# A change to a kernel

A Trainium2 kernel in Tile for eight cores. Each change is traced through the code before it is run; then its result is given, and at the end why.

## The inputs

From the reference program:

~~~python
kernel_name = 'mk_macaron_d1_jaxref_r8_542a7a'
_drawn_inputs = setup_float32
def setup_float32(seed: int=0):
    np.random.seed(seed)
    _w = jnp.asarray
    def _L0_attn_setup():
        import jax, jax.numpy as jnp
        import numpy as np
        B, L, D, H = (4, 128, 128, 16)
        HD = D // H
        MAX_LEN = 128
        SCALE = HD ** 0.5
        def _rel_idx(seq_len):
            r = jnp.arange(seq_len)
            dist = r[None, :] - r[:, None]
            return jnp.clip(dist, -MAX_LEN, MAX_LEN) + MAX_LEN
        key = jax.random.key(0)
        ks = jax.random.split(key, 7)
        sd = 1.0 / np.sqrt(D)
        x = jax.random.normal(ks[0], (B, L, D), dtype=jnp.float32)
        Wq = jax.random.normal(ks[1], (D, D), dtype=jnp.float32) * sd
        Wk = jax.random.normal(ks[2], (D, D), dtype=jnp.float32) * sd
        Wv = jax.random.normal(ks[3], (D, D), dtype=jnp.float32) * sd
        Wo = jax.random.normal(ks[4], (D, D), dtype=jnp.float32) * sd
        pek = jax.random.normal(ks[5], (2 * MAX_LEN + 1, HD), dtype=jnp.float32) / np.sqrt(HD)
        pev = jax.random.normal(ks[6], (2 * MAX_LEN + 1, HD), dtype=jnp.float32) / np.sqrt(HD)
        return {'x': x, 'Wq': Wq, 'Wk': Wk, 'Wv': Wv, 'Wo': Wo, 'pek': pek, 'pev': pev}
    _L0_attn_in = _L0_attn_setup()
    def _L0_ffn_setup():
        import jax, jax.numpy as jnp
        import numpy as np
        B, S, D = (4, 512, 128)
        DD = 4 * D
        N_EXPERTS = 8
        CAPACITY = 1.0
        LN_EPS = 1e-05
        key = jax.random.key(0)
        ks = jax.random.split(key, 8)
        s1 = 1.0 / np.sqrt(D)
        s2 = 1.0 / np.sqrt(DD)
        return {'x': jax.random.normal(ks[0], (B, S, D), jnp.float32), 'gate_w': jax.random.normal(ks[1], (N_EXPERTS, D), jnp.float32) * 0.02, 'ln_w': jnp.ones((D,), jnp.float32), 'ln_b': jnp.zeros((D,), jnp.float32), 'fc1s': jax.random.normal(ks[2], (N_EXPERTS, DD, D), jnp.float32) * s1, 'b1s': jax.random.normal(ks[3], (N_EXPERTS, DD), jnp.float32) * s1, 'fc2s': jax.random.normal(ks[4], (N_EXPERTS, D, DD), jnp.float32) * s2, 'b2s': jax.random.normal(ks[5], (N_EXPERTS, D), jnp.float32) * s2}
    _L0_ffn_in = _L0_ffn_setup()
    _d = {'L0_attn_x': _L0_attn_in['x'], 'L0_attn_Wq': _L0_attn_in['Wq'], 'L0_attn_Wk': _L0_attn_in['Wk'], 'L0_attn_Wv': _L0_attn_in['Wv'], 'L0_attn_Wo': _L0_attn_in['Wo'], 'L0_attn_pek': _L0_attn_in['pek'], 'L0_attn_pev': _L0_attn_in['pev'], 'L0_ffn_gate_w': _L0_ffn_in['gate_w'], 'L0_ffn_ln_w': _L0_ffn_in['ln_w'], 'L0_ffn_ln_b': _L0_ffn_in['ln_b'], 'L0_ffn_fc1s': _L0_ffn_in['fc1s'], 'L0_ffn_b1s': _L0_ffn_in['b1s'], 'L0_ffn_fc2s': _L0_ffn_in['fc2s'], 'L0_ffn_b2s': _L0_ffn_in['b2s']}
    _x0 = _d['L0_attn_x']
    _d['L0_attn_x'] = jax.random.normal(jax.random.fold_in(jax.random.key(0), 1), (16, 256, 128), dtype=_x0.dtype)
    del _x0
    return _d
def setup_float32(seed=0):
    import zlib
    import numpy as np
    out = dict(_drawn_inputs(seed))
    spreads = {'L0_ffn_ln_w': (1.0, 0.6), 'L0_ffn_ln_b': (0.0, 0.8)}
    factors = {'L0_ffn_b1s': 8.0, 'L0_ffn_b2s': 8.0}
    for name, (base, spread) in spreads.items():
        noise = np.random.default_rng([zlib.crc32(name.encode()), seed]).standard_normal(out[name].shape)
        drawn = base * np.exp(spread * noise) if base else spread * noise
        out[name] = jnp.asarray(drawn.astype(out[name].dtype))
    for name, factor in factors.items():
        out[name] = (out[name] * factor).astype(out[name].dtype)
    return out
def setup_inputs():
    return {k: jnp.asarray(v).astype(jnp.bfloat16) for k, v in setup_float32(0).items()}
~~~

## The kernel

This version passes the check below. Parts that the changes do not touch are left out, as marked.

~~~python
import numpy as np
import concourse.bass as bass
from concourse import mybir
F32 = mybir.dt.float32
F16 = mybir.dt.float16
BF = mybir.dt.bfloat16
ACT = mybir.ActivationFunctionType
ALU = mybir.AluOpType
AX = mybir.AxisListType
GROUPS = [list(range(8))]
EPS = 1e-5
ROUNDS = 6
# ... lines 13 to 23 left out
def bcast(ap, dim, n):
    return ap.unsqueeze(dim).broadcast_to(list(ap.shape[:dim]) + [n] + list(ap.shape[dim:]))
def setup(k):
    nc, tc, cst, stg, ps, ins = k.nc, k.tc, k.cst, k.stg, k.ps, k.ins
    k.x_sb = cst.tile([128, 4, 128], BF, name="x_sb")
    fc1n = stg.tile([128, 4, 128], BF, name="fc1n")
    fc2n = stg.tile([128, 512], BF, name="fc2n")
    gln = stg.tile([10, 128], BF, name="gln")
    b1n = stg.tile([8, 512], BF, name="b1n")
    b2n = stg.tile([8, 128], BF, name="b2n")
    wn = {n: stg.tile([128, 128], BF, name="n" + n) for n in ("Wq", "Wk", "Wv", "Wo")}
    ekn = stg.tile([128, 3, 2, 64], BF, name="ekn")
    k.pvn = pvn = stg.tile([128, 2048], BF, name="pvn")
# ... lines 37 to 43 left out
    nc.sync.dma_start(out=b2n[:], in_=ins["L0_ffn_b2s"][:, :])
    for n in ("Wq", "Wk", "Wv", "Wo"):
        nc.sync.dma_start(out=wn[n][:], in_=ins["L0_attn_" + n][:, :])
# ... lines 47 to 51 left out
    k.idb = cst.tile([128, 128], BF, name="idb")
    nc.gpsimd.memset(k.idb[:], 0.0)
    nc.gpsimd.affine_select(k.idb[:], k.idb[:], pattern=[[-1, 128]], compare_op=ALU.not_equal, fill=1.0, base=0, channel_multiplier=1)
    k.idf = cst.tile([128, 128], F32, name="idf")
    nc.gpsimd.memset(k.idf[:], 0.0)
    nc.gpsimd.affine_select(k.idf[:], k.idf[:], pattern=[[-1, 128]], compare_op=ALU.not_equal, fill=1.0, base=0, channel_multiplier=1)
# ... lines 58 to 63 left out
    k.hmr = stg.tile([128, 16], F32, name="hmr")
# ... lines 65 to 67 left out
    jint = stg.tile([128, 1], mybir.dt.int32, name="jint")
# ... lines 69 to 73 left out
    ones = stg.tile([128, 128], BF, name="ones")
# ... lines 75 to 77 left out
    warm = stg.tile([1, 1], F32, name="warm")
    k.warm = warm
    nc.scalar.activation(warm[:], k.ones1[0:1, 0:1], ACT.Exp)
    xTp = ps.tile([128, 4, 128], BF, name="xTp", tag="mid")
    for i in range(4):
        nc.tensor.transpose(xTp[:, i, :], k.x_sb[:, i, :], k.idb[:])
    k.xT0 = cst.tile([128, 4, 128], BF, name="xT0")
    nc.scalar.copy(k.xT0[:], xTp[:])
    w1 = stg.tile([128, 512], BF, name="w1")
    w2 = stg.tile([128, 512], BF, name="w2")
    t1 = ps.tile([128, 4, 128], BF, name="t1", tag="mid")
    for a in range(4):
        nc.tensor.transpose(t1[:, a, :], fc1n[:, a, :], k.idb[:])
    nc.scalar.copy(w1[:], t1[:].rearrange("p a f -> p (a f)"))
# ... lines 92 to 95 left out
    def gate_consts():
        tg = ps.tile([128, 10], BF, name="tg", tag="sm")
        nc.tensor.transpose(tg[:], gln[:], k.idb[0:10, 0:10])
        nc.vector.tensor_copy(k.gwB[:], tg[:, 0:8])
        nc.vector.tensor_copy(gl[:], tg[:])
        gs = ps.tile([128, 8], F32, name="gs", tag="sm")
# ... lines 102 to 104 left out
    def send1():
        cc, s1 = k.cc, k.sems.pop(0)
        i1 = cc.remote_dma_broadcast_einops(k.W1[:], w1[:], remote_sem=s1, repeat="R p f -> S p R f")
        cc.wait_inc(s1, i1, acquire=[k.W1[:]])
    k.send1 = send1
    def send2():
        t2 = ps.tile([128, 4, 128], BF, name="t2", tag="mid")
        f2 = fc2n[:].rearrange("d (p a) -> d a p", a=4)
        for a in range(4):
            nc.tensor.transpose(t2[:, a, :], f2[:, a, :], k.idb[:])
        nc.scalar.copy(w2[:], t2[:].rearrange("p a f -> p (a f)"))
        cc, s2 = k.cc, k.sems.pop(0)
        i2 = cc.remote_dma_broadcast_einops(k.W2[:], w2[:], remote_sem=s2, repeat="R p f -> S p R f")
        cc.wait_inc(s2, i2, acquire=[k.W2[:]])
    k.send2 = send2
    def tables():
# ... lines 121 to 123 left out
        jf = stg.tile([128, 1], F32, name="jf")
        nc.vector.tensor_copy(jf[:], jint[:])
        k.jst = cst.tile([128, ROUNDS], F32, name="jst")
        for r in range(ROUNDS):
            nc.vector.tensor_scalar(k.jst[:, r:r + 1], jf[:], float(WAYS) ** -(r + 1), None, op0=ALU.mult)
    k.tables = tables
    def biases():
        k.b1T = cst.tile([128, 4, 8], F32, name="b1T")
        tb1 = ps.tile([128, 4, 8], BF, name="tb1", tag="mid")
        b1v = b1n[:].rearrange("e (p a) -> e a p", a=4)
        for a in range(4):
            nc.tensor.transpose(tb1[:, a, :], b1v[:, a, :], k.idb[0:8, 0:8])
        nc.vector.tensor_copy(k.b1T[:], tb1[:])
    k.biases = biases
    def tps(dst, src, rows, cols, tag="sm"):
# ... lines 139 to 162 stand in the diff
        mr = stg.tile([128, 8], F32, name="mr")
        nc.vector.tensor_reduce(mr[:], k.hmr[:].rearrange("p (c m) -> p m c", m=8), axis=AX.X, op=ALU.max)
        k.mrev = cst.tile([128, 64], F32, name="mrev")
        nc.vector.tensor_copy(k.mrev[:].rearrange("p (q r) -> p q r", r=8), bcast(mr[:], 1, 8))
        k.bm = cst.tile([128, 2], F32, name="bm")
        nc.vector.tensor_reduce(k.bm[:], hm.rearrange("p (r b s) -> p b r s", b=2, s=2), axis=AX.XY, op=ALU.max)
        rbm = stg.tile([128, 8], F32, name="rbm")
        nc.vector.tensor_reduce(rbm[:], hm.rearrange("p (c s) -> p c s", s=2), axis=AX.X, op=ALU.max)
        hs = stg.tile([128, 16], F32, name="hs")
        nc.vector.tensor_reduce(hs[:], k.idf[:].rearrange("p (c h) -> p h c", h=16), axis=AX.X, op=ALU.max)
        k.SelZ = cst.tile([128, 8, 16, 8], BF, name="SelZ")
        k.WqR = cst.tile([128, 16, 8, 8], BF, name="WqR")
        nc.gpsimd.tensor_copy(k.WqR[:], bcast(k.WqT.rearrange("p (h d) -> p h d", d=8), 2, 8))
        hsb = stg.tile([128, 16, 8], BF, name="hsb")
        nc.gpsimd.tensor_copy(hsb[:], bcast(hs[:], 2, 8))
        k.hsb, k.rbm = hsb, rbm
    k.consts_m = consts_m
    def consts_z():
        nc.gpsimd.tensor_tensor(k.SelZ[:].rearrange("p c h d -> p c (h d)"), bcast(k.hsb[:].rearrange("p h d -> p (h d)"), 1, 8), bcast(k.rbm[:], 2, 128), op=ALU.mult)
    k.consts_z = consts_z
    def consts_b(after):
        nc.vector.tensor_copy(pvn[0:1, 0:1], after)
# ... lines 185 to 196 stand in the diff
    k.consts_p = consts_p
    def consts_c():
        k.EK = cst.tile([128, 384], BF, name="EK")
        t = ps.tile([128, 3, 128], BF, name="tek", tag="sm")
        for t_ in range(3):
            nc.tensor.transpose(t[:, t_, :], ekn[:, t_].rearrange("p c d -> p (c d)"), k.idb[:])
        nc.vector.tensor_copy(k.EK[:], t[:].rearrange("p t c -> p (t c)"))
    k.consts_c = consts_c
    k.WoZ = cst.tile([128, 8, 128], BF, name="WoZ")
    def consts_d(dq=0):
        t = ps.tile([128, 4, 128], BF, name="tz", tag="sm")
        for j in range(4):
            nc.tensor.transpose(t[:, j, :], k.wor[:, 4 * dq + j].rearrange("o c h -> o (c h)"), k.idb[:])
# ... lines 210 to 212 left out
def warm(k, n, tag="big"):
    t = k.ps.tile([128, 512], F32, name="warm", tag=tag)
    for _ in range(n):
        k.nc.tensor.matmul(t[:], lhsT=k.idb[:], rhs=k.xT0[:].rearrange("p i t -> p (i t)"), start=True, stop=True, skip_group_check=True)
def stats(k, x, two):
# ... lines 218 to 227 left out
    if two:
        nc.vector.scalar_tensor_tensor(ve[:, 1], ve[:, 0], EPS, mv[:, :, 1], op0=ALU.mult, op1=ALU.add)
# ... lines 230 to 234 left out
def ffn(k, x, xs, xT, xout, first):
    nc, tc, wk, ps = k.nc, k.tc, k.wk, k.ps
    mv, rs = stats(k, xs, True)
    if not first:
        k.nc.scalar.copy(x[:], xs[:])
    if first:
        k.send1()
        k.gate_consts()
    lg = ps.tile([128, 4, 8], F32, name="lg", tag="sm")
    for i in range(4):
        nc.tensor.matmul(lg[:, i, :], lhsT=xT[:, i, :], rhs=k.gwB[:] if first else k.gwT, start=True, stop=True)
    mg = wk.tile([128, 4, 8], F32, name="mg", tag="mg")
    warm(k, 3 if first else 6)
    nc.vector.tensor_tensor(mg[:], bcast(mv[:, :, 0], 2, 8), bcast(k.gsum[:], 1, 4), op=ALU.mult)
    nc.vector.tensor_tensor(mg[:], lg[:], mg[:], op=ALU.subtract)
    mx = wk.tile([128, 4], F32, name="mx", tag="mx")
    nc.vector.tensor_reduce(mx[:], mg[:], axis=AX.X, op=ALU.max)
    ex = wk.tile([128, 4, 8], F32, name="ex", tag="ex")
    nc.vector.tensor_tensor(ex[:], mg[:], bcast(mx[:], 2, 8), op=ALU.subtract)
    if first:
        k.biases()
        k.send2()
        warm(k, 3)
        k.tables()
    ab = wk.tile([128, 3, 4], F32, name="ab", tag="ab")
    nc.vector.scalar_tensor_tensor(ab[:, 2], mv[:, :, 0], -1.0, rs[:, 1], op0=ALU.mult, op1=ALU.mult)
    yn = wk.tile([128, 4, 128], BF, name="yn", tag="yn")
    tpy = ps.tile([128, 512], BF, name="tpy", tag="mid")
    for i in range(4):
        if i % 2 == 0:
            nc.vector.tensor_scalar(yn[:, i, :], x[:, i, :], mv[:, i, 0:1], rs[:, 1, i:i + 1], op0=ALU.subtract, op1=ALU.mult)
        else:
            nc.scalar.activation(yn[:, i, :], x[:, i, :], ACT.Identity, scale=rs[:, 1, i:i + 1], bias=ab[:, 2, i:i + 1])
    for i in (0, 2, 1, 3):
# ... lines 269 to 276 stand in the diff
    sm = wk.tile([128, 4], F32, name="sm_", tag="sm_")
    nc.vector.tensor_reduce(sm[:], ex[:], axis=AX.X, op=ALU.add)
    nc.vector.reciprocal(sm[:], sm[:])
    p = wk.tile([128, 8, 4], F32, name="p", tag="p")
    nc.vector.tensor_tensor(p[:], ex[:].rearrange("p i e -> p e i"), bcast(sm[:], 1, 8), op=ALU.mult)
    sr = wk.tile([128, 512], F32, name="sr", tag="sr")
    cn = wk.tile([128, ROUNDS], F16, name="cn", tag="cn")
    n = wk.tile([128, ROUNDS], F32, name="n", tag="n")
    ljs = wk.tile([128, ROUNDS], F32, name="ljs", tag="ljs")
    w = wk.tile([128, 8, 4], F32, name="w", tag="w")
    wT = wk.tile([32, 128], BF, name="wT", tag="wT")
# ... lines 288 to 295 left out
    def count(r):
        step = float(WAYS) ** -(r + 1)
        c = ps.tile([128, 16], F32, name="c", tag="sm")
# ... lines 299 to 301 left out
        if r + 1 < ROUNDS:
            nc.vector.tensor_scalar(th[:, r + 1:r + 2], n[:, r:r + 1], step, ljs[:, r:r + 1], op0=ALU.mult, op1=ALU.add)
        nc.vector.tensor_scalar(lo[:, r + 1:r + 2], n[:, r:r + 1], step, lo[:, r:r + 1], op0=ALU.mult, op1=ALU.add)
        if r + 1 < ROUNDS:
            compare(r + 1)
        else:
            inc = cc.remote_dma_broadcast_einops(tr[:], lo[0:1, ROUNDS:ROUNDS + 1], remote_sem=st, repeat="R p c -> S p (R c)")
            cc.wait_inc(st, inc, acquire=[tr[:]])
    def weigh():
        tb = ps.tile([128, 8], F32, name="tb", tag="sm")
        nc.tensor.matmul(tb[:], lhsT=k.ones1[:], rhs=tr[:], start=True, stop=True)
        nc.vector.tensor_tensor(w[:], p[:], bcast(tb[:], 2, 4), op=ALU.is_ge)
        nc.vector.tensor_tensor(w[:], w[:], p[:], op=ALU.mult)
    def weigh_t():
        wTp = ps.tile([32, 128], F32, name="wTp", tag="sm")
        nc.tensor.transpose(wTp[:], w[:].rearrange("p e i -> p (e i)"), k.idf[:])
        nc.vector.tensor_copy(wT[:], wTp[:])
    oe = wk.tile([128, 8, 4, 128], BF, name="oe", tag="oe")
    os = wk.tile([128, 8, 4, 128], BF, name="os", tag="os")
    wb = [bcast(w[:, e, :], 2, 128) for e in range(8)]
# ... lines 322 to 338 stand in the diff
            o[e] = ps.tile([128, 4, 128], F32, name="o", tag="mid")[:]
        for j in range(2):
            a = 2 * f + j
# ... lines 342 to 348 stand in the diff
    nc.tensor.transpose(pTp[:], p[:].rearrange("p e i -> p (e i)"), k.idf[:])
    pT = wk.tile([32, 128], F32, name="pT", tag="pT")
    nc.vector.tensor_copy(pT[:], pTp[:])
    rcv, tr = k.rcv.pop(0), k.tr.pop(0)
    cc, sa, st = k.cc, k.sems.pop(0), k.sems.pop(0)
    inc = cc.remote_dma_broadcast_einops(rcv[:, :], pT[:], remote_sem=sa, rearrange="R (S a) t -> S R (a t)", sizes={"a": 4})
    cc.wait_inc(sa, inc, acquire=[rcv[:, :]])
    nc.vector.tensor_scalar(ab[:, 0], rs[:, 0], 0.5, 1.0, op0=ALU.mult, op1=ALU.add)
    nc.vector.scalar_tensor_tensor(ab[:, 1], mv[:, :, 0], -0.5, rs[:, 0], op0=ALU.mult, op1=ALU.mult)
    lo = wk.tile([128, ROUNDS + 1], F32, name="lo", tag="lo")
# ... lines 359 to 362 left out
    for i in range(4):
        nc.gpsimd.tensor_scalar(base[:, i, :], x[:, i, :], ab[:, 0, i:i + 1], ab[:, 1, i:i + 1], op0=ALU.mult, op1=ALU.add)
    if first:
        k.consts_b(pT[0:1, 0:1])
    up(1)
    warm(k, 4, "sm")
    for u in range(16):
# ... lines 370 to 372 left out
        for ev in at.get(u, ()):
            if ev == "s":
                spread()
            elif ev == "w":
                weigh()
                for e in range(5):
                    (nc.gpsimd if e < 3 else nc.vector).tensor_tensor(os[:, e], oe[:, e], wb[e], op=ALU.mult)
            elif ev == "t":
                weigh_t()
            elif isinstance(ev, str):
# ... lines 383 to 388 stand in the diff
            nc.vector.tensor_copy(oe[:, e], o[e])
        if u == 13:
            nc.vector.tensor_tensor(os[:, 6], o[6], wb[6], op=ALU.mult)
    for e in (5,):
        for i in range(4):
# ... lines 394 to 403 stand in the diff
    av = acc[:].rearrange("p (i d) -> p i d", i=4)
    for t in range(2):
        nc.vector.scalar_tensor_tensor(xout[:, 2 * t:2 * t + 2], av[:, 2 * t:2 * t + 2], 0.5, base[:, 2 * t:2 * t + 2], op0=ALU.mult, op1=ALU.add)
def attention(k, x, x2T):
    nc, wk, ps = k.nc, k.wk, k.ps
    mv, rs = stats(k, x, False)
    x1p = ps.tile([128, 4, 128], F32, name="x1p", tag="sm")
# ... lines 411 to 416 stand in the diff
    xb = wk.tile([128, 4, 128], BF, name="xb", tag="yn")
    for i in range(4):
        if i % 2 == 0:
# ... lines 420 to 433 stand in the diff
    KT = wk.tile([128, 2, 256], BF, name="KT", tag="KT")
    for f in range(2):
        nc.tensor.matmul(qp[:, f, :], lhsT=k.WqT, rhs=xh[:, f], start=True, stop=True)
    nc.scalar.copy(QT[:, 0], qp[:, 0])
    QX = wk.tile([128, 256, 2, 8], BF, name="QX", tag="QX")
    xu = xT[:].rearrange("d (b u q) -> d u q b", b=2, u=4)
    gq = {}
    def qx_mm(u):
        if u == 0:
            t = ps.tile([128, 8, 64, 2], F32, name="gq", tag="big")
            gq[u] = [t[:, 0:4], t[:, 4:8]]
        else:
            gq[u] = [ps.tile([128, 4, 64, 2], F32, name="gq", tag="mid")[:] for _ in range(2)]
        for h in range(8):
            for c in range(2):
                nc.tensor.matmul(gq[u][h // 4][64 * c:64 * c + 64, h % 4], lhsT=k.WqR[:, 8 * c + h].rearrange("p r d -> p (r d)"), rhs=xu[:, u],
                                 start=True, stop=True, skip_group_check=True, tile_position=(0, 64 * c))
    def qx(u, hh):
        dst = QX[:, 64 * u:64 * u + 64, :, 4 * hh:4 * hh + 4].rearrange("p q b h -> p h q b")
        nc.vector.tensor_tensor(dst, gq[u][hh], bcast(bcast(k.mrev[:], 1, 4), 3, 2), op=ALU.mult)
    QH = k.QH[:].rearrange("p (f h b q) -> p f h b q", f=2, h=8, b=2)
    def head(f, h, eng):
# ... lines 456 to 461 stand in the diff
    kp = ps.tile([128, 2, 256], F32, name="kp", tag="sm")
    for f in range(2):
        nc.tensor.matmul(kp[:, f, :], lhsT=k.WkT, rhs=xh[:, f], start=True, stop=True)
    qx_mm(1)
    for h in range(4):
        head(0, h, "a")
    head(0, 4, "v")
    head(0, 5, "v")
    head(0, 6, "v")
    head(0, 7, "v")
# ... lines 472 to 477 stand in the diff
        for kt in range(half + 1):
            P[half, kt] = wk.tile([128, 128, 32], BF, name="P%d%d" % (half, kt), tag="P", bufs=3)
    units = [(u, kt, t) for u in range(4) for kt in reversed(range(u // 2 + 1)) for t in range(2)]
    Ss = {}
    def scores(n):
        u, kt, t = units[n]
        q0 = 64 * u + 32 * t
        Ss[n] = S = ps.tile([128, 2, 512], F32, name="S", tag="big")
        Sc = S[:].rearrange("p c (q b h) -> p c b q h", b=2, h=8)
        for b in range(2):
            for c in range(2):
                nc.tensor.matmul(Sc[:, c, b], lhsT=KTv[64 * c:64 * c + 64, kt, b],
                                 rhs=QH[64 * c:64 * c + 64, u // 2, :, b, q0 % 128:q0 % 128 + 32].rearrange("p h q -> p q h"),
                                 start=(b == 0), stop=False, skip_group_check=True, tile_position=(64 * c, 0))
        for j in range(4):
            q = q0 + 8 * j
            w0 = 128 * kt - q + 255
            for c in range(2):
                nc.tensor.matmul(S[:, c, 128 * j:128 * j + 128], lhsT=k.EK[64 * c:64 * c + 64, w0:w0 + 128],
                                 rhs=QX[64 * c:64 * c + 64, q:q + 8].rearrange("p q b h -> p (q b h)"), start=False, stop=True,
                                 skip_group_check=True, tile_position=(64 * c, 0))
    def exps(n):
        u, kt, t = units[n]
        half = u // 2
        qh = 64 * (u % 2) + 32 * t
        Pt = P[half, kt][:, qh:qh + 32, :]
        nc.scalar.activation(Pt.rearrange("p q (b c h) -> p c (q b) h", b=2, c=2), Ss[n][:].rearrange("p c (x h) -> p c x h", h=8), ACT.Exp, scale=float(8.0 ** -0.5))
        if kt == half:
            nc.gpsimd.affine_select(Pt, Pt, pattern=[[1, 32], [0, 32]], compare_op=ALU.is_ge, fill=0.0, base=qh, channel_multiplier=-1)
    OT = wk.tile([128, 2, 256], BF, name="OT", tag="OT")
    Rl = wk.tile([128, 8, 2, 64], BF, name="Rl", tag="Rl")
    rrm = wk.tile([128, 2, 64], F32, name="rrm", tag="rrm")
    rr = wk.tile([128, 64], F32, name="rr", tag="rr")
    rh = wk.tile([128, 2, 64], BF, name="rh", tag="rh")
    R, O, rcs = {}, {}, {}
    def relv(u, a, kts=None):
        half = u // 2
        kts = range(half, -1, -1) if kts is None else kts
        if (u, a) not in R:
            R[u, a] = ps.tile([128, 8, 33], F32, name="R", tag="mid")
        for j in range(8):
            q4 = 16 * u + 8 * a + j
            q1 = q4 % 32
# ... lines 521 to 541 stand in the diff
        for kt in (range(half, -1, -1) if kts is None else kts):
            for b in bs:
                for h in range(4):
# ... lines 545 to 551 stand in the diff
                for t in range(2):
                    nc.tensor.matmul(rc[:, b, :, r], lhsT=k.SelZ[:, 2 * r + b].rearrange("p h d -> p (h d)"), rhs=rh[:, t, 32 * half:32 * half + 32],
# ... lines 554 to 559 stand in the diff
        for t in range(4):
            nc.tensor.matmul(vp[:, t, :], lhsT=xT[:, 128 * t:128 * t + 128], rhs=k.WvT, start=True, stop=True)
        vv = vp[:].rearrange("p t (g h d) -> p t g h d", g=4, h=4)
        V4 = k.V1[:].rearrange("p t (g h) m -> p t g h m", h=4)
# ... lines 564 to 582 stand in the diff
    for f in after[1]:
        f()
    for n in range(12):
        exps(n)
        if n == 10:
            relv(3, 0, [0])
        if n + 2 < 12:
            scores(n + 2)
            for f in after.get(n + 2, ()):
                f()
    relv(3, 1, [0])
    def check():
        ok = wk.tile([128, 2, 64], BF, name="ok", tag="ok")
        oks = wk.tile([128, 2], F32, name="oks", tag="oks")
# ... lines 597 to 603 stand in the diff
    okp = ps.tile([1, 2], F32, name="okp", tag="big")
    nc.tensor.matmul(okp[:], lhsT=k.onesf[:], rhs=oks[:], start=True, stop=True)
# ... lines 606 to 613 stand in the diff
    for r in range(4):
        nc.tensor.matmul(yv[r].rearrange("p (b q) -> p b q", b=2), lhsT=k.WoT, rhs=OTv[:, r], start=True, stop=False, skip_group_check=True)
    for d in range(8):
        for r in range(4):
            nc.tensor.matmul(yv[r], lhsT=k.WoZ[32 * r:32 * r + 32, d, :], rhs=Rl[32 * r:32 * r + 32, d].rearrange("p b q -> p (b q)"),
                             start=False, stop=(d == 7), skip_group_check=True, tile_position=(32 * r, 0))
    xo = ps.tile([128, 4, 128], F32, name="xo", tag="sm")
    for rp in range(2):
        nc.vector.tensor_tensor(x2T[:, 2 * rp:2 * rp + 2, :], ys[rp][:, :, 0:128], x1T[:, 2 * rp:2 * rp + 2, :], op=ALU.add)
# ... lines 623 to 629 stand in the diff
    sk = nc.dram_tensor("sl_s", [2, 128, 512], F32)
    pk = nc.dram_tensor("sl_p", [2, 128, 512], BF)
    ska, pka = sk[:, :, :], pk[:, :, :]
    bad = nc.values_load(k.flag[:], min_val=0, max_val=2)
    with tc.If(bad > 0):
        zero = wk.tile([128, 512], BF, name="zero", tag="zero")
        nc.vector.memset(zero[:], 0.0)
# ... lines 637 to 643 stand in the diff
            nc.sync.dma_start(out=qkv[t].rearrange("(b p) q -> p b q", b=2), in_=sb[:])
# ... lines 645 to 658 stand in the diff
                rl = wk.tile([128, 512], F32, name="rl", tag="rl")
                nc.vector.memset(rl[:, 256:512], 0.0)
                nc.vector.tensor_copy(rl[:, 0:256], S[:, 0])
                nc.sync.dma_start(out=sk[f], in_=rl[:])
                sc = wk.tile([128, 256], F32, name="sc", tag="sc")
                nc.sync.dma_start(out=sc[:], in_=bass.AP(tensor=ska.tensor, offset=ska.offset + 65536 * f + 255 - 128 * f, ap=[[511, 128], [1, 256]]))
                nc.vector.tensor_tensor(sc[:], sc[:], S[:, 1], op=ALU.add)
                nc.gpsimd.affine_select(sc[:], sc[:], pattern=[[-1, 256]], compare_op=ALU.is_ge, fill=-1e37, base=128 * f, channel_multiplier=1)
                mx = wk.tile([128, 4], F32, name="mx2", tag="mx2")
                nc.vector.tensor_reduce(mx[:, 0:1], sc[:], axis=AX.X, op=ALU.max)
                nc.vector.tensor_scalar(sc[:], sc[:], mx[:, 0:1], None, op0=ALU.subtract)
                p = wk.tile([128, 256], F32, name="p2", tag="p2")
                nc.scalar.activation(p[:], sc[:], ACT.Exp, scale=float(8.0 ** -0.5), accum_out=mx[:, 1:2])
                nc.vector.reciprocal(mx[:, 2:3], mx[:, 1:2])
                pb = wk.tile([128, 256], BF, name="pb", tag="pb")
                nc.vector.tensor_scalar(pb[:], p[:], mx[:, 2:3], None, op0=ALU.mult)
# ... lines 675 to 687 stand in the diff
            nc.sync.dma_start(out=oT[bass.ds(i * 8, 8), :], in_=os[:])
        ot = wk.tile([128, 2, 256], BF, name="ot", tag="ot")
        nc.sync.dma_start(out=ot[:], in_=oT[:, :].rearrange("(b p) q -> p b q", b=2))
        nc.vector.tensor_copy(OT[:, :, 0:128], ot[:, :, 0:128])
# ... lines 692 to 698 stand in the diff
    k.nc, k.tc, k.ins = nc, tc, ins
    with (
        tc.tile_pool(name="cst", bufs=1) as cst,
        tc.tile_pool(name="stg", bufs=1) as stg,
        tc.tile_pool(name="wk", bufs=1) as wk,
        tc.tile_pool(name="ps", bufs=2, space=bass.MemoryType.PSUM) as ps,
    ):
        k.cst, k.stg, k.wk, k.ps = cst, stg, wk, ps
        k.W1 = cst.tile([128, 8, 512], BF, name="W1")
        k.W2 = cst.tile([128, 8, 512], BF, name="W2")
        k.rcv = [nc.dram_tensor("rcv%d" % t, [8, 512], F32) for t in range(2)]
        k.tr = [cst.tile([1, 8], F32, name="tr%d" % t) for t in range(2)]
        every = [cst.tile([128, 8, 256], BF, name="every%d" % t) for t in range(2)]
        x1 = cst.tile([128, 4, 128], F32, name="x1")
        x2 = cst.tile([128, 4, 128], F32, name="x2")
        x2T = cst.tile([128, 4, 128], F32, name="x2T")
        x3 = cst.tile([128, 4, 128], BF, name="x3")
        k.QH = cst.tile([128, 4096], BF, name="QH")
        outsb = [k.W1[:], k.W2[:], every[0][:], every[1][:]] + [t[:, :] for t in k.rcv + k.tr]
# ... lines 718 to 724 stand in the diff
            k.cc, k.sems = cc, list(cc.sems)
            setup(k)
            ffn(k, k.x_sb, k.x_sb, k.xT0, x1, True)
            if STAGE >= 2:
                xo = attention(k, x1, x2T)
                if STAGE == 2:
                    nc.scalar.copy(x2[:], xo[:])
            if STAGE >= 3:
                ffn(k, x2, xo, x2T, x3, False)
            else:
                nc.vector.tensor_copy(x3[:], (x1 if STAGE == 1 else x2)[:])
            sf = k.sems[-2:]
            for t in range(2):
                inc = cc.remote_dma_broadcast_einops(every[t][:], x3[:, 2 * t:2 * t + 2].rearrange("p t d -> p (t d)"), remote_sem=sf[t], repeat="R p f -> S p R f")
# ... lines 739 to 744 left out
~~~

## The check

Each version is built for the chip and then run in the instruction-level simulator with its race detector on. The run must end, and the outputs must be finite and agree with the reference within bounds. A version can fail by a data race, a semaphore race, a deadlock, NaN or inf, wrong values, a read of memory that it has not written, or a refusal by the build. The simulator fills memory that was never written with NaN and refuses most reads of bytes that still belong to an earlier tile. Tile gives a tile its slot at its first write; tiles of one tag take their slots in the order in which the code first writes them, while other ready work may be reordered; a deadlock over slots is found when the kernel is built.

## Change 1, to the kernel above

~~~diff
--- before.py
+++ after.py
@@ -139,24 +139,26 @@
         t = ps.tile([cols, rows], BF, name="tp", tag=tag)
         nc.tensor.transpose(t[:], src, k.idb[0:rows, 0:rows])
         nc.vector.tensor_copy(dst, t[:])
+    k.im = stg.tile([32, 4], F32, name="im")
+    k.rep = stg.tile([8, 32], BF, name="rep")
+    def consts_x():
+        nc.vector.tensor_reduce(k.im[:], k.idf[0:32, 0:32].rearrange("p (e i) -> p i e", i=4), axis=AX.X, op=ALU.max)
+        nc.vector.tensor_copy(k.rep[:].rearrange("p (e i) -> p e i", i=4), bcast(k.idf[0:8, 0:8], 2, 4))
+    k.consts_x = consts_x
     def consts_a():
-        im = stg.tile([32, 4], F32, name="im")
-        nc.vector.tensor_reduce(im[:], k.idf[0:32, 0:32].rearrange("p (e i) -> p i e", i=4), axis=AX.X, op=ALU.max)
         b2p = ps.tile([32, 128], F32, name="b2p", tag="sm")
-        rep = stg.tile([8, 32], BF, name="rep")
-        nc.vector.tensor_copy(rep[:].rearrange("p (e i) -> p e i", i=4), bcast(k.idf[0:8, 0:8], 2, 4))
-        nc.tensor.matmul(b2p[:], lhsT=rep[:], rhs=b2n[:], start=True, stop=True)
+        nc.tensor.matmul(b2p[:], lhsT=k.rep[:], rhs=b2n[:], start=True, stop=True)
         k.b2x = cst.tile([32, 4, 128], BF, name="b2x")
-        nc.vector.tensor_tensor(k.b2x[:], bcast(b2p[:], 1, 4), bcast(im[:], 2, 128), op=ALU.mult)
+        nc.vector.tensor_tensor(k.b2x[:], bcast(b2p[:], 1, 4), bcast(k.im[:], 2, 128), op=ALU.mult)
     k.consts_a = consts_a
     def qkvo():
         k.WT = cst.tile([128, 4, 128], BF, name="WT")
         t = ps.tile([128, 4, 128], BF, name="tw", tag="sm")
         for j, n in enumerate(("Wq", "Wk", "Wv", "Wo")):
             nc.tensor.transpose(t[:, j, :], wn[n][:], k.idb[:])
-        nc.scalar.copy(k.WT[:], t[:])
+        nc.vector.tensor_copy(k.WT[:], t[:])
         k.WqT, k.WkT, k.WvT, k.WoT = [k.WT[:, j, :] for j in range(4)]
-    k.qkvo = qkvo
+    k.consts_q = qkvo
     def consts_m():
         k.mcol = cst.tile([128, 8], F32, name="mcol")
         nc.vector.tensor_reduce(k.mcol[:], hm.rearrange("p (c m) -> p m c", m=8), axis=AX.X, op=ALU.max)
@@ -185,12 +187,12 @@
         for c in range(2):
             nc.sync.dma_start(out=ekn[:, :, c, :], in_=bass.AP(tensor=ta.tensor, offset=ta.offset, ap=[[8, 128], [1024, 3], [1, 64]]))
         nc.sync.dma_start(out=pvn[:], in_=bass.AP(tensor=ta.tensor, offset=ta.offset + 391 * 8 + 56, ap=[[8, 128], [1, 2048]]))
+        k.wor = stg.tile([128, 8, 8, 16], BF, name="wor")
+        nc.gpsimd.tensor_copy(k.wor[:], bcast(wn["Wo"][:].rearrange("o (h d) -> o d h", d=8), 2, 8))
         k.PVS = cst.tile([128, 64, 33], BF, name="PVS")
         nc.gpsimd.memset(k.PVS[:, :, 32:33], 1.0)
         k.V1 = cst.tile([128, 4, 16, 32], BF, name="V1")
         nc.gpsimd.memset(k.V1[:], 0.0)
-        k.wor = stg.tile([128, 8, 8, 16], BF, name="wor")
-        nc.gpsimd.tensor_copy(k.wor[:], bcast(wn["Wo"][:].rearrange("o (h d) -> o d h", d=8), 2, 8))
     k.consts_b = consts_b
     def consts_p():
         nc.gpsimd.tensor_copy(k.PVS[:, :, 0:32], pvn[:].rearrange("p (c m) -> p c m", m=32))
@@ -269,8 +271,6 @@
         nc.tensor.transpose(tpy[:, i * 128:(i + 1) * 128], yn[:, i, :], k.idb[:])
     nc.vector.tensor_tensor(ex[:], ex[:], bcast(rs[:, 0], 2, 8), op=ALU.mult)
     nc.scalar.activation(ex[:], ex[:], ACT.Exp)
-    if first:
-        k.qkvo()
     nc.scalar.activation(k.warm[:], k.ones1[0:1, 0:1], ACT.Gelu_apprx_tanh)
     yT = wk.tile([128, 512], BF, name="yT", tag="yT")
     nc.vector.tensor_scalar(yT[:], tpy[:], k.lnT[:, 0:1], k.lnT[:, 1:2], op0=ALU.mult, op1=ALU.add)
@@ -322,17 +322,21 @@
     hs, hT, o = {}, {}, {}
     def up(u):
         e, f = u // 2, u % 2
-        hs[u] = h = ps.tile([128, 2, 512], F32, name="h", tag="big")
+        if u:
+            h = ps.tile([128, 2, 512], F32, name="h", tag="big")
+            hs[u] = [h[:, j, :] for j in range(2)]
+        else:
+            hs[u] = [ps.tile([128, 512], F32, name="h", tag="mid")[:] for _ in range(2)]
         for j in range(2):
             a = 2 * f + j
-            nc.tensor.matmul(h[:, j, :], lhsT=k.W1[:, e, 128 * a:128 * a + 128], rhs=yT[:], start=True, stop=True)
+            nc.tensor.matmul(hs[u][j], lhsT=k.W1[:, e, 128 * a:128 * a + 128], rhs=yT[:], start=True, stop=True)
     def gelu(u):
         e, f = u // 2, u % 2
         if f == 0:
             hT[e] = wk.tile([128, 4, 512], BF, name="hT", tag="hT", bufs=3)
         for j in range(2):
             a = 2 * f + j
-            nc.scalar.activation(hT[e][:, a, :], hs[u][:, j, :], ACT.Gelu_apprx_tanh, bias=k.b1T[:, a, e:e + 1])
+            nc.scalar.activation(hT[e][:, a, :], hs[u][j], ACT.Gelu_apprx_tanh, bias=k.b1T[:, a, e:e + 1])
     def down(u):
         e, f = u // 2, u % 2
         if f == 0:
@@ -342,7 +346,8 @@
             for i in range(4):
                 nc.tensor.matmul(o[e][:, i, :], lhsT=hT[e][:, a, i * 128:(i + 1) * 128], rhs=k.W2[:, e, 128 * a:128 * a + 128],
                                  start=(a == 0 and i == 0), stop=(a == 3), skip_group_check=True)
-    acc = None
+    def gather(e):
+        nc.tensor.matmul(acc[:], lhsT=k.idb[:], rhs=os[:, e].rearrange("p i d -> p (i d)"), start=False, stop=False, skip_group_check=True)
     at = k.slots[0 if first else 1]
     up(0)
     pTp = ps.tile([32, 128], F32, name="pTp", tag="sm")
@@ -383,6 +388,12 @@
                 getattr(k, "consts_" + ev)()
             else:
                 count(ev)
+        if u == 15:
+            acc = ps.tile([128, 512], F32, name="acc", tag="sm")
+            nc.tensor.matmul(acc[:], lhsT=wT[:], rhs=k.b2x[:].rearrange("p i d -> p (i d)"), start=True, stop=False, skip_group_check=True)
+            gather(3)
+            gather(4)
+            gather(0)
         down(u)
         e = u // 2
         if u % 2 and e < 6:
@@ -394,10 +405,8 @@
             nc.scalar.activation(os[:, e, i], oe[:, e, i], ACT.Copy, scale=w[:, e, i:i + 1])
     if first:
         nc.scalar.activation(k.warm[:], hT[7][0:1, 3, 0:1], ACT.Exp)
-    acc = ps.tile([128, 512], F32, name="acc", tag="sm")
-    nc.tensor.matmul(acc[:], lhsT=wT[:], rhs=k.b2x[:].rearrange("p i d -> p (i d)"), start=True, stop=False, skip_group_check=True)
-    for e in (0, 1, 3, 4, 6, 2, 5):
-        nc.tensor.matmul(acc[:], lhsT=k.idb[:], rhs=os[:, e].rearrange("p i d -> p (i d)"), start=False, stop=False, skip_group_check=True)
+    for e in (6, 1, 5, 2):
+        gather(e)
     for t in range(2):
         nc.vector.tensor_tensor(os[:, 7, 2 * t:2 * t + 2], o[7][:, 2 * t:2 * t + 2], wb[7][:, 2 * t:2 * t + 2], op=ALU.mult)
         nc.tensor.matmul(acc[:, 256 * t:256 * t + 256], lhsT=k.idb[:], rhs=os[:, 7, 2 * t:2 * t + 2].rearrange("p i d -> p (i d)"), start=False, stop=True, skip_group_check=True)
@@ -411,6 +420,7 @@
     for i in range(4):
         nc.tensor.transpose(x1p[:, i, :], x[:, i, :], k.idf[:])
     x1T = wk.tile([128, 4, 128], F32, name="x1T", tag="x1T")
+    nc.scalar.copy(x1T[:], x1p[:])
     warm(k, 6)
     nb = wk.tile([128, 4], F32, name="nb", tag="nb")
     nc.vector.scalar_tensor_tensor(nb[:], mv[:, :, 0], -1.0, rs[:, 0], op0=ALU.mult, op1=ALU.mult)
@@ -420,14 +430,14 @@
             nc.vector.tensor_scalar(xb[:, i, :], x[:, i, :], mv[:, i, 0:1], rs[:, 0, i:i + 1], op0=ALU.subtract, op1=ALU.mult)
         else:
             nc.scalar.activation(xb[:, i, :], x[:, i, :], ACT.Identity, scale=rs[:, 0, i:i + 1], bias=nb[:, i:i + 1])
-    nc.scalar.copy(x1T[:], x1p[:])
     tpx = ps.tile([128, 4, 128], BF, name="tpa", tag="sm")
     for i in (0, 2, 1, 3):
         nc.tensor.transpose(tpx[:, i, :], xb[:, i, :], k.idb[:])
     xT = wk.tile([128, 512], BF, name="xT", tag="yT")
-    xTv = xT[:].rearrange("d (c r) -> d r c", r=4)
-    nc.vector.tensor_copy(xTv[:, 0:4:2], tpx[:, 0:4:2])
-    nc.scalar.copy(xTv[:, 1:4:2], tpx[:, 1:4:2])
+    xTv = xT[:].rearrange("d (b c r) -> d b r c", b=2, r=4)
+    tpv = tpx[:].rearrange("d r (b c) -> d b r c", b=2)
+    nc.vector.tensor_copy(xTv[:, 0], tpv[:, 0])
+    nc.scalar.copy(xTv[:, 1], tpv[:, 1])
     xh = xT[:].rearrange("d (b f q) -> d f b q", b=2, f=2)
     qp = ps.tile([128, 2, 256], F32, name="qp", tag="sm")
     QT = wk.tile([128, 2, 256], BF, name="QT", tag="QT")
@@ -456,6 +466,8 @@
         src = QT[:, f].rearrange("p (b q) -> p b q", b=2)
         if eng == "v":
             nc.vector.tensor_scalar(QH[:, f, h], src, k.mcol[:, h:h + 1], None, op0=ALU.mult)
+        elif eng == "p":
+            nc.gpsimd.tensor_tensor(QH[:, f, h], src, bcast(bcast(k.mcol[:, h:h + 1], 1, 2)[:, :, 0], 2, 128), op=ALU.mult)
         else:
             nc.scalar.activation(QH[:, f, h], src, ACT.Copy, scale=k.mcol[:, h:h + 1])
     qx_mm(0)
@@ -472,6 +484,8 @@
     qx(0, 0)
     qx(0, 1)
     nc.scalar.copy(KT[:, 0], kp[:, 0])
+    nc.scalar.copy(QT[:, 1], qp[:, 1])
+    nc.scalar.copy(KT[:, 1], kp[:, 1])
     KTv = KT[:].rearrange("p f (b q) -> p f b q", b=2)
     P = {}
     for half in range(2):
@@ -521,21 +535,25 @@
             for kt in kts:
                 nc.tensor.matmul(R[u, a][:, j, :], lhsT=P[half, kt][:, 4 * q1:4 * q1 + 4, :].rearrange("p r c -> p (r c)"),
                                  rhs=k.PVS[:, 63 - q4 + 32 * kt, :], start=(j == 0 and kt == half), stop=(kt == 0), skip_group_check=True)
-    def relv_out(u, check=None):
+    def relv_rec(u, check=None):
         sl = slice(16 * u, 16 * u + 16)
         for a in range(2):
             nc.vector.reciprocal(rr[:, 16 * u + 8 * a:16 * u + 8 * a + 8], R[u, a][:, :, 32])
+        c = check() if check else None
         nc.vector.tensor_copy(rh[:, 0, sl], rr[:, sl])
         nc.vector.tensor_tensor(rh[:, 1, sl], rr[:, sl], rh[:, 0, sl], op=ALU.subtract)
-        c = check() if check else None
-        nc.vector.tensor_tensor(rrm[:, :, sl], bcast(rr[:, sl], 1, 2), bcast(k.bm[:], 2, 16), op=ALU.mult)
-        for a in range(2):
-            s8 = slice(16 * u + 8 * a, 16 * u + 8 * a + 8)
-            for r in range(4):
-                pr = slice(32 * r, 32 * r + 32)
-                src = R[u, a][pr, :, 8 * (3 - r):8 * (3 - r) + 8].rearrange("p q m -> p m q")
-                nc.vector.tensor_tensor(Rl[pr, :, :, s8], bcast(src, 2, 2), bcast(rrm[pr, :, s8], 1, 8), op=ALU.mult)
         return c
+    def relv_mul(u, a):
+        s8 = slice(16 * u + 8 * a, 16 * u + 8 * a + 8)
+        nc.vector.tensor_tensor(rrm[:, :, s8], bcast(rr[:, s8], 1, 2), bcast(k.bm[:], 2, 8), op=ALU.mult)
+        for r in range(4):
+            pr = slice(32 * r, 32 * r + 32)
+            src = R[u, a][pr, :, 8 * (3 - r):8 * (3 - r) + 8].rearrange("p q m -> p m q")
+            nc.vector.tensor_tensor(Rl[pr, :, :, s8], bcast(src, 2, 2), bcast(rrm[pr, :, s8], 1, 8), op=ALU.mult)
+    def relv_out(u):
+        relv_rec(u)
+        relv_mul(u, 0)
+        relv_mul(u, 1)
     def content(half, kts=None, bs=range(2)):
         if half not in O:
             O[half] = ps.tile([128, 2, 128], F32, name="O", tag="sm")
@@ -545,7 +563,7 @@
                     for g in range(4):
                         nc.tensor.matmul(O[half][32 * g:32 * g + 32, b, :], lhsT=k.V1[:, 2 * b + kt, 4 * g + h, :], rhs=P[half, kt][:, :, 16 * b + 4 * g + h],
                                          start=(b == 0 and h == 0 and kt == half), stop=(h == 3 and kt == 0), skip_group_check=True, tile_position=(0, 32 * g))
-    def content_out(half):
+    def content_out(half, between=None):
         rc = ps.tile([128, 2, 32, 4], F32, name="rc", tag="sm")
         for b in range(2):
             for r in range(4):
@@ -554,6 +572,8 @@
                                      start=(t == 0), stop=(t == 1), skip_group_check=True)
         rcs = wk.tile([128, 2, 128], F32, name="rcs", tag="rcs", bufs=2)
         (nc.vector.tensor_copy if half == 0 else nc.scalar.copy)(rcs[:], rc[:].rearrange("p b q r -> p b (q r)"))
+        if between:
+            between()
         nc.vector.tensor_tensor(OT[:, :, 128 * half:128 * half + 128], O[half][:], rcs[:], op=ALU.mult)
     def values():
         vp = ps.tile([128, 4, 128], F32, name="vp", tag="sm")
@@ -564,19 +584,17 @@
         for h in range(4):
             nc.vector.tensor_copy(V4[:, :, :, h, 8 * h:8 * h + 8], vv[:, :, :, h, :])
     def heads1():
-        nc.vector.tensor_copy(QT[:, 1], qp[:, 1])
-        nc.vector.tensor_copy(KT[:, 1], kp[:, 1])
         for h in range(8):
-            head(1, h, "v")
+            head(1, h, "p" if h < 2 else "v")
     after = {
         1: [lambda: qx(1, 0), lambda: qx(1, 1), lambda: qx_mm(2), heads1, lambda: qx(2, 0), lambda: qx(2, 1)],
-        3: [values],
         4: [lambda: qx_mm(3), lambda: qx(3, 0), lambda: qx(3, 1)],
+        5: [values],
         6: [lambda: relv(0, 0), lambda: relv(0, 1), lambda: relv_out(0)],
-        7: [lambda: relv(1, 0), lambda: relv(1, 1), lambda: relv_out(1)],
-        8: [lambda: content(0), lambda: content_out(0)],
+        8: [lambda: relv(1, 0), lambda: relv(1, 1), lambda: relv_out(1)],
+        9: [lambda: content(0), lambda: content_out(0)],
         10: [lambda: relv(2, 0), lambda: relv(2, 1), lambda: relv_out(2)],
-        11: [lambda: relv(3, 0, [1]), lambda: relv(3, 1, [1]), lambda: content(1, [1])],
+        11: [lambda: content(1, [1]), lambda: relv(3, 0, [1]), lambda: relv(3, 1, [1])],
     }
     scores(0)
     scores(1)
@@ -597,7 +615,7 @@
         nc.vector.tensor_scalar(ok[:, 0], rr[:], 2.0 ** -100, None, op0=ALU.is_ge, op1=ALU.add, accum_out=oks[:, 0:1])
         nc.vector.tensor_scalar(ok[:, 1], rr[:], 2.0 ** 60, None, op0=ALU.is_le, op1=ALU.add, accum_out=oks[:, 1:2])
         return oks
-    oks = relv_out(3, check)
+    oks = relv_rec(3, check)
     content(1, [0], range(1))
     bad = wk.tile([1, 2], F32, name="bad", tag="bad")
     k.flag = wk.tile([1, 1], mybir.dt.int32, name="flag", tag="flag")
@@ -606,8 +624,10 @@
     content(1, [0], range(1, 2))
     nc.vector.tensor_scalar(bad[:], okp[:], 8191.5, None, op0=ALU.is_lt)
     nc.vector.tensor_tensor(k.flag[:], bad[:, 0:1], bad[:, 1:2], op=ALU.add)
-    guarded(k, xT, OT, O[1], rh, Rl)
-    content_out(1)
+    guarded(k, xT, OT, O[1], rh, rr, Rl, [R[3, 0], R[3, 1]])
+    content_out(1, lambda: relv_mul(3, 0))
+    relv_mul(3, 1)
+    warm(k, 2)
     OTv = OT[:].rearrange("p b (q r) -> p r b q", r=4)
     ys = [ps.tile([128, 2, 512], F32, name="y", tag="big") for _ in range(2)]
     yv = [ys[r // 2][:, r % 2, 0:128] for r in range(4)]
@@ -623,7 +643,7 @@
         for i in range(2 * rp, 2 * rp + 2):
             nc.tensor.transpose(xo[:, i, :], x2T[:, i, :], k.idf[:])
     return xo
-def guarded(k, xT, OT, O1, rh, Rl):
+def guarded(k, xT, OT, O1, rh, rr, Rl, Rs):
     nc, tc, wk, ps = k.nc, k.tc, k.wk, k.ps
     qkv = nc.dram_tensor("sl_qkv", [3, 256, 256], BF)
     oT = nc.dram_tensor("sl_o", [256, 256], BF)
@@ -637,7 +657,7 @@
         for h in range(2):
             nc.sync.dma_start(out=pk[h], in_=zero[:])
         for t, W in enumerate((k.WqT, k.WkT, k.WvT)):
-            pr = ps.tile([128, 512], F32, name="pr", tag="mid")
+            pr = ps.tile([128, 512], F32, name="pr", tag="big")
             nc.tensor.matmul(pr[:], lhsT=W, rhs=xT[:], start=True, stop=True)
             sb = wk.tile([128, 2, 256], BF, name="sb", tag="sb", bufs=2)
             nc.vector.tensor_copy(sb[:], pr[:].rearrange("p (b q) -> p b q", b=2))
@@ -645,14 +665,14 @@
         with tc.For_i(0, 32, 1) as i:
             t3 = wk.tile([8, 3, 256], BF, name="t3", tag="t3")
             nc.sync.dma_start(out=t3[:], in_=qkv[:, bass.ds(i * 8, 8), :].rearrange("t d q -> d t q"))
-            vt = ps.tile([128, 2, 8], BF, name="vt", tag="mid")
+            vt = ps.tile([128, 2, 8], BF, name="vt", tag="big")
             for kt in range(2):
                 nc.tensor.transpose(vt[:, kt], t3[:, 2, 128 * kt:128 * kt + 128], k.idb[0:8, 0:8])
             vk = wk.tile([128, 2, 8], BF, name="vk", tag="vk")
             nc.vector.tensor_copy(vk[:], vt[:])
             os = wk.tile([8, 256], BF, name="os8", tag="os8")
             for f in range(2):
-                S = ps.tile([128, 2, 256], F32, name="S2", tag="mid")
+                S = ps.tile([128, 2, 256], F32, name="S2", tag="big")
                 q8 = t3[:, 0, 128 * f:128 * f + 128]
                 nc.tensor.matmul(S[:, 0], lhsT=q8, rhs=k.EK[0:8, 7:263], start=True, stop=True, skip_group_check=True)
                 nc.tensor.matmul(S[:, 1], lhsT=q8, rhs=t3[:, 1, :], start=True, stop=True, skip_group_check=True)
@@ -675,13 +695,13 @@
                 nc.sync.dma_start(out=bass.AP(tensor=pka.tensor, offset=pka.offset + 65536 * f + 255 - 128 * f, ap=[[511, 128], [1, 256]]), in_=pb[:])
                 pj = wk.tile([128, 256], BF, name="pj", tag="pj")
                 nc.sync.dma_start(out=pj[:], in_=pk[f, :, 0:256])
-                pt = ps.tile([128, 4, 128], BF, name="pt", tag="mid")
+                pt = ps.tile([128, 4, 128], BF, name="pt", tag="big")
                 for j in range(2):
                     nc.tensor.transpose(pt[:, j], pb[:, 128 * j:128 * j + 128], k.idb[:])
                     nc.tensor.transpose(pt[:, 2 + j], pj[:, 128 * j:128 * j + 128], k.idb[:])
                 pts = wk.tile([128, 4, 128], BF, name="pts", tag="pts")
                 nc.vector.tensor_copy(pts[:], pt[:])
-                o = ps.tile([8, 128], F32, name="o8", tag="mid")
+                o = ps.tile([8, 128], F32, name="o8", tag="big")
                 for j, lt in enumerate((vk[:, 0], vk[:, 1], k.pvn[:, 0:8], k.pvn[:, 1024:1032])):
                     nc.tensor.matmul(o[:], lhsT=lt, rhs=pts[:, j], start=(j == 0), stop=(j == 3))
                 nc.vector.tensor_copy(os[:, 128 * f:128 * f + 128], o[:])
@@ -692,7 +712,10 @@
         nc.vector.tensor_copy(O1[:], ot[:, :, 128:256])
         nc.vector.memset(rh[:, 0, 32:64], 1.0)
         nc.vector.memset(rh[:, 1, 32:64], 0.0)
+        nc.vector.memset(rr[:], 0.0)
         nc.vector.memset(Rl[:], 0.0)
+        for R in Rs:
+            nc.vector.memset(R[:], 0.0)
 def kernel(tc, ins, outs):
     nc = tc.nc
     k = Ctx()
@@ -718,7 +741,7 @@
         ET = mybir.EngineType
         four = {ET.Pool, ET.PE, ET.DVE, ET.Activation}
         k.slots = [
-            {0: ["s"], 1: ["d"], 2: ["m"], 3: [0], 4: [1], 5: ["p", "e"], 6: [2], 7: [3], 8: ["c", "z", "a"], 9: [4], 10: [5], 12: ["w"], 13: ["t"]},
+            {0: ["s"], 1: ["q"], 2: ["m"], 3: [0], 4: [1], 5: ["p", "c"], 6: [2], 7: [3, "x"], 8: ["d", "z", "a"], 9: [4], 10: [5], 11: ["e"], 12: ["w"], 13: ["t"]},
             {0: ["s"], 3: [0], 4: [1], 6: [2], 7: [3], 9: [4], 10: [5], 12: ["w"], 13: ["t"]},
         ]
         with tc.collective(replica_groups=GROUPS, shared_outs=outsb, sems=8) as cc, tc.manual_schedule(engines=four):
~~~

### Trace

1. The diff in order.
- `consts_x` takes the writes of `k.im` and `k.rep` out of `consts_a`. `qkvo` becomes `consts_q`, with a vector copy out of the "sm" tile `tw`.
- `consts_b`: the `k.wor` copy goes ahead of the two memsets.
- `ffn`: the early `k.qkvo()` call goes. `up(0)` takes two one-bank "mid" tiles. `hs[u]` becomes a list of views. `acc` ("sm") opens at u = 15 and `gather` adds the terms.
- `attention`: the `x1T` copy moves up, `xT` is split by b, the `QT`/`KT` second halves go to scalar, and heads (1,0) and (1,1) go to gpsimd.
- `relv_out` splits into `relv_rec` and `relv_mul`. `content_out` gets `between`. The `after` keys shift.
- `guarded`: PSUM tag "mid" becomes "big", with new memsets of `rr` and both R tiles.
- `k.slots[0]` is reordered.

2. PSUM room. "big" holds 2 tiles of 2 x 512 x 4 = 4096 bytes, so 4 banks. "mid" and "sm" hold 2 banks each. That totals 8, and no tile grew: `h` in "mid" is 512 x 4 = 2048 bytes, one bank.

3. Is every constant made before it is read? Slot 1 runs `consts_q`, which sets `k.WqT`. Slot 2 runs `consts_m`, which reads it in `k.WqT.rearrange`. `consts_b` runs before the loop and reads only `wn["Wo"]`, loaded in setup. Slot 7 is `[3, "x"]` and writes `k.im` and `k.rep`; slot 8's "a" reads both. Slot 5's "c" reads `ekn`, whose DMAs are issued in `consts_b`. Slot 8's "d" reads `k.wor`, also from `consts_b`. `consts_e` is not printed; its name was already in the old slot table. `k.WoZ` is read only in attention. Every producer comes first.

4. The names resolve: "q" and "x" reach `getattr(k, "consts_" + ev)`, and both attributes are set. The removed call was the only printed use of `k.qkvo`.

5. Could `up(0)` in "mid" block? The order is `tpy`, h0, h1, then o[0] in `down(0)`. The two h tiles need both slots, so h1 waits for `tpy`, whose reader is the `yT` operation. That is written before `up(0)`, whose matmuls need `yT` anyway. o[0] then needs h0 released by the first half of `gelu(0)`, which reads `hs[0][0]` and must run before `down(0)` can read `hT[0]`. The lines calling `gelu` and the next `up` are left out, but `up(1)` uses "big", so no wait points back at o[0]. In the second call the earlier "mid" tiles are R[3,0] and R[3,1], last read by `relv_mul` in attention. The chain only runs forward.

6. `acc` early. At u = 15 the PE reads `wT`, written by `weigh_t` at u = 13, then os[3], os[4] and os[0], all written at the "w" event of u = 12. oe[4] for that event comes from u = 9. `acc` needs an "sm" slot: the last takers are `c` of round 5 (u = 10), `tb` (12) and `wTp` (13), each read by vector work already issued. `down(15)` queues behind the wait for gpsimd's os[0], but that product needs only `oe[0]` and `w`, so no cycle forms.

7. Is every expert summed once? 3, 4, 0 in the loop, then 6, 1, 5, 2: seven, and 7 separately by halves with `stop=True`. `start=True` is only on the `wT` matmul. The PSUM rule in the Trainium skill, that `first_mm` clears a whole bank's bits on the 32-partition quadrants the matmul writes, matters here: `down` uses "mid" banks, so no other start touches `acc`'s bank. The name `acc` is bound in `ffn`'s scope before `gather(3)` runs.

8. `xT`. Old index: column c*4 + r from tpx[:, r, c], c up to 127. New: (b*64 + c)*4 + r from tpx[:, r, 64b + c]. For b = 1, c = 0, r = 1, both give 257. Vector and scalar write disjoint halves [0,256) and [256,512). Both read one bank of `tpx`, and Tile serialises two engines in one bank within a tensor.

9. Gpsimd heads. `k.mcol[:, h:h + 1]` is [128,1]; the inner bcast gives [128,2,1], indexing gives [128,2], and the outer gives [128,2,128]. `src` and `QH[:, f, h]` are [128,2,128]. All three are in SBUF, so the ban on GPSIMD with PSUM is not hit. `QT[:, 1]` is copied by scalar before `heads1`. The first user is `scores(4)`, issued at n = 2; these Pool operations precede even `exps(0)`'s select in program order, and Tile places the cross-engine wait.

10. Are `qp` and `kp` released before "sm" is wanted? Their scalar copies precede `scores(0)`; `vp` comes at key 5, then O[0], rc and O[1]. At key 9 O[0] and rc fill both slots, and the OT product releases O[0] before key 11 opens O[1].

11. Timing of P. Units 0-1 are u = 0, 2-3 u = 1, 4-7 u = 2, 8-9 (u = 3, kt = 1), 10-11 (u = 3, kt = 0). Key m runs after `exps(m-2)`: key 8 (n = 6) needs units 2-3, key 9 needs 0-3, key 10 (n = 8) needs 4-7, key 11 (n = 9) needs 4-5 and 8-9. All are met. `values` at key 5 precedes `content(0)` at key 9.

12. "mid" in attention: gq1, gq2, gq3, R0, R1, R2, R3, two each. Each pair is read before the next is first written; R1 moving to key 8 still precedes R2 at key 10. R3 now lives through `guarded`, which would starve if it still used "mid"; it asks for "big" throughout. There the S tiles are finished by `exps(11)` and `okp` is read into `bad` before the branch.

13. `relv_mul` shapes: rrm[:, :, s8] is [128,2,8]; src becomes [32,8,8], then [32,8,2,8], matching Rl[pr, :, :, s8]. `rr` for u = 3 is written in `relv_rec` before `check` and before `relv_mul`. If the branch is taken, `rr` and R are zero, so the later products leave Rl at zero and finite. `Rl` is complete before the WoZ matmuls.

14. After `guarded`, `warm(k, 2)` takes one "big" tile with no reader, then the two `y` tiles rotate through; `okp` is already consumed. In the loop, vt, S2, pt and o8 need at most two live slots: S2's last read is the `sc` add, before `pt`. `x1T` moved up still follows the `x1p` transposes.

15. Forecast. No fault emerges from the printed lines. The riskiest change is R[3,*] staying live across `guarded`; it closes at `tag="big"` there and at `relv_mul(3, 1)` before the next "mid" request. A residual risk lies in the unprinted loop lines around `gelu`. The version should pass.

Verdict before the run: it passes the check (chance of passing: 85 in 100).

### Result

The version passed the check.

## Why change 1 passed

A near version deadlocked:

~~~text
concourse.bass_interp.DeadlockException: Deadlock detected!
Tile pr_1345 (needed by I-1346, InstMatmult from kernel.py::661) is waiting for a slot of tag 'mid' of pool 'ps' (bufs=2); all of that tag's slots are held by R_1244, R_1253.
If the tiles on a line above must be live at the same time, raise bufs= for their tag or give some of them another tag.
Core 0, ins I-1348, InstTensorCopy from kernel.py::663 deadlocked waiting for instruction I-1346, InstMatmult from kernel.py::661 to complete in instruction I-1348
Core 0, ins I-1349, InstDMACopy from kernel.py::664 deadlocked waiting for instruction I-1348, InstTensorCopy from kernel.py::663 to complete in instruction I-1349
[cut]
~~~

From that version to this one:

~~~diff
--- before.py
+++ after.py
@@ -658,5 +658,5 @@
             nc.sync.dma_start(out=pk[h], in_=zero[:])
         for t, W in enumerate((k.WqT, k.WkT, k.WvT)):
-            pr = ps.tile([128, 512], F32, name="pr", tag="mid")
+            pr = ps.tile([128, 512], F32, name="pr", tag="big")
             nc.tensor.matmul(pr[:], lhsT=W, rhs=xT[:], start=True, stop=True)
             sb = wk.tile([128, 2, 256], BF, name="sb", tag="sb", bufs=2)
@@ -666,5 +666,5 @@
             t3 = wk.tile([8, 3, 256], BF, name="t3", tag="t3")
             nc.sync.dma_start(out=t3[:], in_=qkv[:, bass.ds(i * 8, 8), :].rearrange("t d q -> d t q"))
-            vt = ps.tile([128, 2, 8], BF, name="vt", tag="mid")
+            vt = ps.tile([128, 2, 8], BF, name="vt", tag="big")
             for kt in range(2):
                 nc.tensor.transpose(vt[:, kt], t3[:, 2, 128 * kt:128 * kt + 128], k.idb[0:8, 0:8])
@@ -673,5 +673,5 @@
             os = wk.tile([8, 256], BF, name="os8", tag="os8")
             for f in range(2):
-                S = ps.tile([128, 2, 256], F32, name="S2", tag="mid")
+                S = ps.tile([128, 2, 256], F32, name="S2", tag="big")
                 q8 = t3[:, 0, 128 * f:128 * f + 128]
                 nc.tensor.matmul(S[:, 0], lhsT=q8, rhs=k.EK[0:8, 7:263], start=True, stop=True, skip_group_check=True)
@@ -696,5 +696,5 @@
                 pj = wk.tile([128, 256], BF, name="pj", tag="pj")
                 nc.sync.dma_start(out=pj[:], in_=pk[f, :, 0:256])
-                pt = ps.tile([128, 4, 128], BF, name="pt", tag="mid")
+                pt = ps.tile([128, 4, 128], BF, name="pt", tag="big")
                 for j in range(2):
                     nc.tensor.transpose(pt[:, j], pb[:, 128 * j:128 * j + 128], k.idb[:])
@@ -702,5 +702,5 @@
                 pts = wk.tile([128, 4, 128], BF, name="pts", tag="pts")
                 nc.vector.tensor_copy(pts[:], pt[:])
-                o = ps.tile([8, 128], F32, name="o8", tag="mid")
+                o = ps.tile([8, 128], F32, name="o8", tag="big")
                 for j, lt in enumerate((vk[:, 0], vk[:, 1], k.pvn[:, 0:8], k.pvn[:, 1024:1032])):
                     nc.tensor.matmul(o[:], lhsT=lt, rhs=pts[:, j], start=(j == 0), stop=(j == 3))
~~~

The place most easily broken is the life of `R[3, 0]` and `R[3, 1]`. `relv_rec(3, check)` now reads those tiles only for the reciprocals; its other work is on `rr` and `rh`. The products that read those tiles come after the branch: `content_out(1, lambda: relv_mul(3, 0))` and `relv_mul(3, 1)`. Both tiles, tag "mid" with two slots, therefore stay live across `guarded`, which also clears them with `nc.vector.memset(R[:], 0.0)`.

The line that keeps this right is `pr = ps.tile([128, 512], F32, name="pr", tag="big")`, and the same tag on `vt`, `S2`, `pt` and `o8`. The near version differs only in those five tags. Its message says `pr_1345` waits for a "mid" slot while all are held by `R_1244` and `R_1253`. They cannot be released until readers written after the branch have run, so nothing could free a slot. That rule comes from the message and from the order of the code.

"big" is free there: the last `S` tiles are read by `exps(10)` and `exps(11)`, and `okp` is read into `bad` before the call. Inside the loop each "big" tile has its last reader before a third is asked for. In the earlier kernel `relv_out(3, check)` finished with both R tiles before `guarded`, which protected the "mid" tags.

On a chip. No chip run of this version is shown, and a pass in the simulator leaves that open.

The trace in hindsight. Step 12 decided it: it says R3 "now lives through `guarded`" and that `guarded` would starve on "mid", which is what the near version's message shows. Step 14 closes the other half, that "big" has room inside the branch.

Step 3 is false in "reads only `wn["Wo"]`": `consts_b` also reads its argument, `nc.vector.tensor_copy(pvn[0:1, 0:1], after)`, which is `pT`, written before the call, and its DMAs read a table through `ta`. The conclusion on order stands.

Step 6's list of the last "sm" takers passes over the event "e" that the new table puts at u = 11. The body of `consts_e` is left out; if it takes an "sm" tile as `consts_d` does, the list lacks that tile. `tb` and `wTp` still come after it and are the last two before `acc`, so the conclusion holds.

Step 3 on `consts_e` and step 5 on the `gelu` calls rested on left-out lines; the pass settles those slot orders. Whether the values of the `bad > 0` arm are right, as argued in step 13, is not settled by the lines shown.

To carry over. When a change moves the last read of a PSUM tile past a guarded block, check every tile that the block requests under the same tag against the slots still held, and check the tag it is moved to in the same way.
